# A change to a kernel

A Trainium2 kernel in raw Bass. Each change is traced through the code before it is run; then its result is given, and at the end why.

## The inputs

The reference program's inputs, by name, type and shape:

~~~text
x: float32 [128, 64, 256]
cond_256: float32 [128, 64]
L0_cond_weight: float32 [256]
L0_cond_bias: float32 [256]
L0_cond_lin_w: float32 [256, 64]
L0_cond_lin_b: float32 [256]
L1_cond_attn_gamma_w: float32 [256, 64]
L1_cond_attn_beta_w: float32 [256, 64]
L1_cond_W_q: float32 [256, 256]
L1_cond_W_k: float32 [256, 256]
L1_cond_W_v: float32 [256, 256]
L1_cond_W_o: float32 [256, 256]
L1_cond_attn_alpha_w: float32 [256, 64]
L1_cond_ffn_gamma_w: float32 [256, 64]
L1_cond_ffn_beta_w: float32 [256, 64]
L1_cond_gate_w: float32 [1024, 256]
L1_cond_hidden_w: float32 [1024, 256]
L1_cond_out_w: float32 [256, 1024]
L1_cond_out_b: float32 [256]
L1_cond_ffn_alpha_w: float32 [256, 64]
~~~

## The kernel

This version passes the check below. Parts that the changes do not touch are left out, as marked.

~~~python
from contextlib import ExitStack
import concourse.bass as bass
from concourse import mybir
ALU = mybir.AluOpType
ACT = mybir.ActivationFunctionType
F32 = mybir.dt.float32
F32R = mybir.dt.float32r
AX_X = mybir.AxisListType.X
P = 128
BATCH, SEQ, D = 128, 64, 256
HEADS, DH, HID, COND = 16, 16, 1024, 64
TOKENS = BATCH * SEQ
KT = D // P
HT = HID // P
BLK = 512
TILES = BLK // P
NBLK = TOKENS // BLK
PART = BLK // 2
PSEQ = PART // SEQ
NPART = 2 * NBLK
# ... lines 21 to 24 left out
ROOT_D = D ** -0.5
LN_EPS, RMS_EPS = 1e-5, 1e-6
SHIFT, A_GAMMA, A_BETA, A_ALPHA, F_GAMMA, F_BETA, F_ALPHA = range(7)
WQ, WK, WV, WO = range(4)
LN_W, LN_B, LIN_B, OUT_B = range(4)
RES = 5
FFN_AT = 12
# ... lines 32 to 40 stand in the diff
        def sb(name, shape, dt=F32):
            return ctx.enter_context(nc.sbuf_tensor(name, shape, dt))
        def sem(name):
            return ctx.enter_context(nc.semaphore(name))
        psum = ctx.enter_context(nc.psum_tensor("psum", [P, 8, BLK], F32))
        bank = [psum[:, i] for i in range(8)]
        gate_bank, hidden_bank, y_bank = bank[0], bank[1], bank[2]
# ... lines 48 to 52 left out
        vecs = sb("vecs", [P, 4, KT])
# ... lines 54 to 65 left out
        x_res = sb("x_res", [P, RES, KT, BLK])
# ... lines 67 to 71 left out
        squares_a = sb("squares_a", [P, KT, PART])
        square_sum_a = sb("square_sum_a", [P, PART])
        square_mean = sb("square_mean", [P, 4])
        mean_sq = sb("mean_sq", [P, 4])
        normed_a = sb("normed_a", [P, KT, PART])
        xn_hi = sb("xn_hi", [P, KT, PART], F32R)
        xn_lo = sb("xn_lo", [P, KT, PART], F32R)
        q_heads = sb("q_heads", [P, 2, KT, PSEQ, SEQ])
        w_raw = sb("w_raw", [P, 4 * KT * D])
        k_heads = sb("k_heads", [P, 2, KT, PSEQ, 2 * SEQ])
        v_diag = sb("v_diag", [P, 2, PSEQ, 2 * NC, VW])
# ... lines 83 to 87 left out
        att_hi = sb("att_hi", [P, 2, PART], F32R)
        att_lo = sb("att_lo", [P, 2, PART], F32R)
        gated_a = sb("gated_a", [P, KT, PART])
        squares_f = sb("squares_f", [P, KT, PART])
        square_sum_f = sb("square_sum_f", [P, PART])
        normed_f = sb("normed_f", [P, KT, PART])
        xf_hi = [sb(f"xf_hi{i}", [P, KT, PART], F32R) for i in range(2)]
        xf_lo = [sb(f"xf_lo{i}", [P, KT, PART], F32R) for i in range(2)]
        tanh = sb("tanh", [P, BLK])
        late = sb("late", [P, 4 * BLK])
        prod_hi = [sb(f"prod_hi{i}", [P, 3 * PART], F32R) for i in range(2)]
# ... lines 99 to 105 stand in the diff
        half_loaded, rest_loaded = sem("half_loaded"), sem("rest_loaded")
        ffn_loaded = sem("ffn_loaded")
        x_loaded = [sem(f"x_loaded{i}") for i in range(2)]
        stored = [sem(f"stored{i}") for i in range(RES)]
        consts_set, v_cleared, zeros_made = sem("consts_set"), sem("v_cleared"), sem("zeros_made")
        w_hi_made, w_lo_made, pairs_made = sem("w_hi_made"), sem("w_lo_made"), sem("pairs_made")
        ffn_hi_made, ffn_lo_made = sem("ffn_hi_made"), sem("ffn_lo_made")
        mod_mm, mod_out, shift_made = sem("mod_mm"), sem("mod_out"), sem("shift_made")
        stats_made, merged, var_made, rstd_made = sem("stats_made"), sem("merged"), sem("var_made"), sem("rstd_made")
        x_normed, x_turned, res_made = sem("x_normed"), sem("x_turned"), sem("res_made")
        squared_a, sq_sum_a, squared_f, sq_sum_f = sem("squared_a"), sem("sq_sum_a"), sem("squared_f"), sem("sq_sum_f")
        ms_mm, ms_read, ms_out = sem("ms_mm"), sem("ms_read"), sem("ms_out")
        inv_made, inv_spread = sem("inv_made"), sem("inv_spread")
        gamma_a, scaled_a, xn_a = sem("gamma_a"), sem("scaled_a"), sem("xn_a")
        hi_a, lo_a = sem("hi_a"), sem("lo_a")
        k_mm, k_out, q_mm, q_out, v_mm, v_out = (sem("k_mm"), sem("k_out"), sem("q_mm"), sem("q_out"),
                                                 sem("v_mm"), sem("v_out"))
        scored, least_made = sem("scored"), sem("least_made")
        scores_read, exp_made = sem("scores_read"), sem("exp_made")
        sum_made, inv_sum_made, probs_made = sem("sum_made"), sem("inv_sum_made"), sem("probs_made")
        probs_turned, probsT_out, attended = sem("probs_turned"), sem("probsT_out"), sem("attended")
        att_hi_made, att_lo_made, wo_mm = sem("att_hi_made"), sem("att_lo_made"), sem("wo_mm")
        gated_a_made, resid_made = sem("gated_a_made"), sem("resid_made")
        gamma_f, scaled_f, xn_f = sem("gamma_f"), sem("scaled_f"), sem("xn_f")
        hi_f, lo_f = sem("hi_f"), sem("lo_f")
# ... lines 131 to 136 stand in the diff
        def is_seq(g):
            return 0 <= g < BATCH
        def is_step(f):
            return 0 <= f < FFN_STEPS
        def wide(g):
            return g < FFN_AT and g % 2 == 0
# ... lines 143 to 149 stand in the diff
            return mod[:, row, :, m * PSEQ:(m + 1) * PSEQ].unsqueeze(3).broadcast_to([P, KT, PSEQ, SEQ])
        def kt_mod(row, kt, m):
            return mod[:, row, kt, m * PSEQ:(m + 1) * PSEQ].unsqueeze(2).broadcast_to([P, PSEQ, SEQ])
        def by_seq(ap):
            return ap.rearrange("p (s t) -> p s t", t=SEQ)
        def kt_by_seq(ap):
            return ap.rearrange("p k (s t) -> p k s t", t=SEQ)
        def res_part(m):
            return x_res[:, m // 2 % RES, :, m % 2 * PART:(m % 2 + 1) * PART]
        def proj_bank(w, m):
            return y_bank if m == 0 and w in (WQ, WV) else work
        def by_kt(ap):
            return ap.rearrange("p (k c) -> p k c", k=KT)
        def mod_bank(i, width):
            return bank[(0, 2, 3, 4)[i // 4]][:, i % 4 * P:i % 4 * P + width]
        def split_cols(w, i):
            return w[:, i].rearrange("p k d -> p (k d)")
        def raw_weight(i):
            return w_raw[:, i * KT * D:(i + 1) * KT * D]
# ... lines 169 to 175 stand in the diff
                sp.dma_start(xin[b % 2][:], x[b * BLK:(b + 1) * BLK, :].rearrange("(t p) d -> p t d", p=P)
                             ).then_inc(x_loaded[b % 2], 16)
            def load_half(i):
                sp.dma_start(xin[0][:, 2 * i:2 * i + 2], x[i * PART:(i + 1) * PART, :].rearrange("(t p) d -> p t d", p=P)
                             ).then_inc(half_loaded if i == 0 else x_loaded[0], 16)
            def load_mod(first, last, signal):
                sp.dma_start(mod_stage[:, first * D:last * D].rearrange("p (w d) -> p w d", d=D),
                             mod_w[first:last].rearrange("w c d -> c w d")).then_inc(signal, 16)
            def store(m):
                sp.wait_ge(y_made, m + 1)
                sp.dma_start(out_t.rearrange("(k p) c -> p k c", p=P)[:, :, m * PART:(m + 1) * PART], res_part(m)
                             ).then_inc(stored[m // 2 % RES], 16)
            sp.dma_start(cond_sb[0:COND, 0:BATCH], cond_t).then_inc(mod_loaded, 16)
            load_mod(SHIFT, A_BETA, mod_loaded)
            load_half(0)
            sp.dma_start(ident[:], identity).then_inc(loaded, 16)
            sp.dma_start(vecs[:], feat_vecs).then_inc(loaded, 16)
            sp.dma_start(mask[:], head_mask).then_inc(loaded, 16)
            load_half(1)
            load_mod(A_BETA, F_ALPHA + 1, rest_loaded)
            sp.dma_start(w_raw[:].rearrange("p (w k d) -> p w k d", w=4, k=KT),
                         attn_w.rearrange("w (k p) d -> p w k d", p=P)).then_inc(attn_loaded, 16)
            load_x(1)
            for i, w in enumerate((gate_w, hidden_w)):
                sp.dma_start(ffn_raw[i].rearrange("p (k h) -> p k h", k=KT),
# ... lines 201 to 217 stand in the diff
                pe.matmul(out, stat_hi, mov_hi, start=first, stop=False)
                pe.matmul(out, stat_hi, mov_lo, start=False, stop=False)
                return pe.matmul(out, stat_lo, mov_hi, start=False, stop=last)
            def modulation(first, rows):
                for i in range(first * KT, (first + rows) * KT):
                    row, kt = i // KT, i % KT
                    mm = pe.matmul(mod_bank(i, P), mod_stage[:, row * D + kt * P:row * D + (kt + 1) * P],
                                   cond_sb[0:COND, 0:BATCH], start=True, stop=True)
                mm.then_inc(mod_mm, 1)
            def norm_bank_read(j, grp):
                if j == 0 and is_part(grp + 2):
                    pe.wait_ge(res_made, 2 * (grp + 2) + 2)
                if j == 1 and is_group(grp):
                    pe.wait_ge(ms_read, grp + 3)
                if j == 2 and is_part(grp + 2):
                    pe.wait_ge(scaled_a, grp + 3)
                if j == 2 and is_part(grp - 2):
                    pe.wait_ge(scaled_f, grp - 1)
            def norm_bank_free(s):
                norm_bank_read(norm_step(s - 1), (s - 1) // PSEQ)
                if s - FFN_AT >= 1:
                    pe.wait_ge(prod_made, min(s - FFN_AT, FFN_STEPS))
            def turn_x(m):
                pe.wait_ge(x_normed, m + 1)
                for i in range(2):
                    for kt in range(KT):
                        mm = pe.transpose(norm_bank[:, kt * PART + i * P:kt * PART + (i + 1) * P],
                                          xin[m // 2 % 2][:, m % 2 * 2 + i, kt * P:(kt + 1) * P], ident[:])
                mm.then_inc(x_turned, 1)
            def turn_squares(grp):
                if is_part(grp + 2):
# ... lines 249 to 251 left out
                if is_part(grp - 2):
# ... lines 253 to 256 left out
            def spread_inverses(grp):
                pe.wait_ge(inv_made, grp + 3)
                cols = norm_cols(grp, 1)
                for i in range(cols.start, cols.stop):
                    mm = pe.transpose(norm_bank[:, i * P:(i + 1) * P], mean_sq[:, i:i + 1].broadcast_to([P, P]),
                                      ident[:])
                mm.then_inc(inv_spread, 1)
            def project(w, m):
                out = proj_bank(w, m)
                for mt in range(KT):
                    for kt in range(KT):
                        mm = three_pass(out[:, mt * PART:(mt + 1) * PART], w_hi[:, w, kt, mt * P:(mt + 1) * P],
                                        w_lo[:, w, kt, mt * P:(mt + 1) * P], xn_hi[:, kt], xn_lo[:, kt],
                                        kt == 0, kt == KT - 1)
                return mm
            def keys(m):
                if m == 0:
                    pe.wait_ge(w_lo_made, 4)
                pe.wait_ge(lo_a, m + 1)
                if m >= 3:
                    pe.wait_ge(gated_a_made, m - 2)
                elif m == 2:
                    pe.wait_ge(v_out, m)
                elif m == 1:
                    pe.wait_ge(k_out, m)
                project(WK, m).then_inc(k_mm, 1)
            def queries(m):
                if m >= 1:
                    pe.wait_ge(k_out, m + 1)
                project(WQ, m).then_inc(q_mm, 1)
            def values(m):
                pe.wait_ge(q_out, m + 1)
                for t in range(2):
                    tok = slice(t * P, (t + 1) * P)
                    for kt in range(KT):
                        mm = three_pass(proj_bank(WV, m)[:, t * D:(t + 1) * D], xn_hi[:, kt, tok], xn_lo[:, kt, tok],
                                        w_hi[:, WV, kt], w_lo[:, WV, kt], kt == 0, kt == KT - 1)
                mm.then_inc(v_mm, 1)
            def attention_out(m):
                pe.wait_ge(att_lo_made, m + 1)
                pe.wait_ge(v_out, min(m + 3, NPART))
                if m + 3 > NPART:
                    pe.wait_ge(gated_a_made, m)
                for mt in range(KT):
                    for hh in range(2):
                        mm = three_pass(work[:, mt * PART:(mt + 1) * PART], w_hi[:, WO, hh, mt * P:(mt + 1) * P],
                                        w_lo[:, WO, hh, mt * P:(mt + 1) * P], att_hi[:, hh], att_lo[:, hh],
                                        hh == 0, hh == 1)
                mm.then_inc(wo_mm, 1)
            def score_banks_free(s):
                if is_seq(s - 1):
                    pe.wait_ge(scores_read, s)
                if s % PSEQ == 3 and is_part(s // PSEQ - 1):
                    pe.wait_ge(att_lo_made, s // PSEQ)
            def score(g):
                m, j = g // PSEQ, g % PSEQ
# ... lines 313 to 316 left out
                for kt in range(KT):
                    for r in range(4):
                        rows = slice(r * QUAD, (r + 1) * QUAD)
                        mm = pe.matmul(score_bank[r][kt * SEQ:(kt + 1) * SEQ, 0:2 * SEQ], q_heads[rows, m % 2, kt, j],
                                       k_heads[rows, m % 2, kt, j], start=True, stop=True)
                mm.then_inc(scored, 1)
            def turn_probs(g):
# ... lines 324 to 326 left out
                if g + 2 - FFN_AT >= 1:
                    pe.wait_ge(act_made, g + 2 - FFN_AT)
# ... lines 329 to 331 left out
            def times_values(g):
                m, j = g // PSEQ, g % PSEQ
# ... lines 334 to 342 left out
                mm.then_inc(attended, 1)
            def up(out, which, t, m):
                for kt in range(KT):
                    cols = slice(kt * HID + t * P, kt * HID + (t + 1) * P)
                    mm = three_pass(out, ffn_hi[:, which, cols], ffn_lo[:, which, cols], xf_hi[m % 2][:, kt],
                                    xf_lo[m % 2][:, kt], kt == 0, kt == KT - 1)
                return mm
# ... lines 350 to 356 stand in the diff
                    pe.wait_ge(act_made, f)
                if is_seq(f + FFN_AT - 2):
                    pe.wait_ge(probsT_out, f + FFN_AT - 1)
                for u in range(2):
                    mm = up(gate_bank[:, u * PART:(u + 1) * PART], 0, 2 * q + u, m)
                mm.then_inc(gate_mm, 1)
            def hidden(f):
                m, q = f // PSEQ, f % PSEQ
                if f >= 1:
                    pe.wait_ge(prod_made, f)
                norm_bank_read(norm_step(f + FFN_AT), (f + FFN_AT) // PSEQ)
                for u in range(2):
                    mm = up(hidden_bank[:, u * PART:(u + 1) * PART], 1, 2 * q + u, m)
                mm.then_inc(hidden_mm, 1)
# ... lines 371 to 376 stand in the diff
                    pe.wait_ge(gated_f_made, m)
                for mt in range(KT):
                    for u in range(2):
                        cols = slice((2 * q + u) * D + mt * P, (2 * q + u) * D + (mt + 1) * P)
                        tok = slice(u * PART, (u + 1) * PART)
                        out = y_bank[:, mt * PART:(mt + 1) * PART]
                        hi = prod_hi[f % 2][:, tok]
                        if q == 0 and mt == 0 and u == 0:
                            pe.matmul(by_kt(y_bank), ffn_hi[:, 2, cols],
# ... lines 386 to 390 left out
                        mm = pe.matmul(out, ffn_lo[:, 2, cols], hi, start=False,
                                       stop=q == 3 and mt == KT - 1 and u == 1)
                mm.then_inc(out_mm, 1)
# ... lines 394 to 397 left out
            for s in range(FIRST_SLOT, LAST_SLOT):
                grp, j, f = s // PSEQ, s % PSEQ, s - FFN_AT
                if is_seq(s - 2):
                    turn_probs(s - 2)
                score_banks_free(s)
                if is_seq(s - 3):
# ... lines 404 to 415 stand in the diff
                if s == FIRST_SLOT + 2:
                    spread_inverses(grp)
                if s == FIRST_SLOT + 1:
                    pe.wait_ge(rest_loaded, 16)
# ... lines 420 to 435 stand in the diff
                    gate(f)
                    hidden(f)
                if is_step(f - 1):
                    down(f - 1)
        @block.vector
        def _(dve):
# ... lines 442 to 449 left out
            def merge_stats(b, no, tiles=slice(0, TILES)):
                even_mean, odd_mean = stats[:, tiles, 1], stats[:, tiles, 4]
                dve.wait_ge(stats_made, no)
                dve.tensor_tensor(merge[:, 0, tiles], even_mean, odd_mean, ALU.add)
                dve.tensor_tensor(merge[:, 1, tiles], even_mean, odd_mean, ALU.subtract)
                dve.tensor_tensor(merge[:, 2, tiles], stats[:, tiles, 2], stats[:, tiles, 5], ALU.add).then_inc(merged, 1)
                dve.wait_ge(merged, 2 * no - 1)
                dve.tensor_scalar(mean[b % 2][:, tiles], merge[:, 0, tiles], 0.5, None, ALU.mult)
                dve.scalar_tensor_tensor(out=merge[:, 3, tiles], in0=merge[:, 1, tiles], scalar=0.25,
                                         in1=merge[:, 1, tiles], op0=ALU.mult, op1=ALU.mult)
                dve.tensor_scalar(merge[:, 4, tiles], merge[:, 2, tiles], 1.0 / D, LN_EPS, ALU.mult, ALU.add
                                  ).then_inc(merged, 1)
                dve.wait_ge(merged, 2 * no)
                dve.tensor_tensor(rstd[b % 2][:, tiles], merge[:, 3, tiles], merge[:, 4, tiles], ALU.add
# ... lines 464 to 470 left out
            def normalise_half(b, i, no):
                dve.wait_ge(rstd_made, no)
                for t in (2 * i, 2 * i + 1):
                    op = dve.tensor_scalar(xin[b][:, t], xin[b][:, t], mean[b][:, t:t + 1], rstd[b][:, t:t + 1],
                                           ALU.subtract, ALU.mult)
                op.then_inc(x_normed, 1)
            def make_residual(m):
                b = m // 2
# ... lines 479 to 485 stand in the diff
                for kt in range(KT):
                    dve.scalar_tensor_tensor(out=by_seq(res_part(m)[:, kt]), in0=by_seq(norm_bank[:, kt * PART:(kt + 1) * PART]),
                                             scalar=w_sq[:, kt:kt + 1], in1=kt_mod(SHIFT, kt, m),
                                             op0=ALU.mult, op1=ALU.add).then_inc(res_made, 1)
            def find_least(g):
                dve.wait_ge(scored, g + 1)
# ... lines 492 to 502 left out
            def invert_sums(g):
# ... lines 504 to 507 left out
                dve.tensor_reduce(row_sum[g % 2][:], probs[g % 2][:].rearrange("p (h k) -> p h k", k=SEQ), AX_X,
                                  ALU.add).then_inc(sum_made, 1)
# ... lines 510 to 517 left out
            def gate_attention(m):
# ... lines 519 to 523 left out
                dve.tensor_tensor(kt_by_seq(gated_a[:]), kt_by_seq(by_kt(work)), part_mod(A_ALPHA, m), ALU.mult
                                  ).then_inc(gated_a_made, 1)
            def mean_squares_out(grp):
# ... lines 527 to 530 left out
                dve.tensor_reduce(square_mean[:, cols], norm_bank.rearrange("p (n c) -> p n c", c=P)[:, cols], AX_X, ALU.add
                                  ).then_inc(ms_read, 1)
                dve.wait_ge(ms_read, grp + 3)
                dve.tensor_scalar(mean_sq[:, cols], square_mean[:, cols], RMS_EPS, None, ALU.add).then_inc(ms_out, 1)
            def scale_by_rms(normed, first):
                return dve.tensor_tensor(normed[:], normed[:],
                                         norm_bank[:, first:first + PART].unsqueeze(1).broadcast_to([P, KT, PART]),
                                         ALU.mult)
            def scale_a(m):
                dve.wait_ge(inv_spread, m + 1)
                dve.wait_ge(gamma_a, m + 1)
                scale_by_rms(normed_a, 0).then_inc(scaled_a, 1)
            def scale_f(m):
                dve.wait_ge(inv_spread, m + 5)
                dve.wait_ge(gamma_f, m + 1)
                scale_by_rms(normed_f, PART).then_inc(scaled_f, 1)
# ... lines 547 to 550 left out
            def activate(f):
# ... lines 552 to 554 left out
                dve.scalar_tensor_tensor(out=act_gate, in0=tanh[:], scalar=1.0, in1=gate_bank,
                                         op0=ALU.add, op1=ALU.mult).then_inc(act_made, 1)
            def product(f):
                dve.wait_ge(act_made, f + 1)
                dve.wait_ge(hidden_mm, f + 1)
                if f >= 1:
                    dve.wait_ge(prod_lo_made, f)
                dve.tensor_tensor(prod, hidden_bank, act_gate, ALU.mult).then_inc(prod_made, 1)
            def product_lo(f):
                dve.wait_ge(prod_hi_made, f + 1)
                if f >= 2:
# ... lines 566 to 583 stand in the diff
            def split_attention_weights(w):
                dve.wait_ge(w_hi_made, w + 1)
                dve.tensor_tensor(split_cols(w_lo, w), raw_weight(w), split_cols(w_hi, w).bitcast(F32), ALU.subtract
                                  ).then_inc(w_lo_made, 1)
            half_stats(0)
            dve.wait_ge(loaded, 16 * 3)
            dve.tensor_tensor(scaled_bias[:], vecs[:, LN_W], vecs[:, LN_B], ALU.mult).then_inc(shift_made, 1)
            dve.tensor_tensor(w_sq[:], vecs[:, LN_W], vecs[:, LN_W], ALU.mult)
            dve.tensor_tensor(pair[:], mask[:, 0:2], mask[:, 2:4], ALU.add).then_inc(pairs_made, 1)
            dve.wait_ge(shift_made, 1)
            dve.tensor_tensor(shift_vec[:], scaled_bias[:], vecs[:, LN_B], ALU.add).then_inc(shift_made, 1)
# ... lines 595 to 597 left out
            for kt in range(KT):
                op = dve.tensor_scalar(mod[:, SHIFT, kt], mod[:, SHIFT, kt], vecs[:, LN_W, kt:kt + 1],
                                       shift_vec[:, kt:kt + 1], ALU.mult, ALU.add)
            op.then_inc(shift_made, 1)
            half_stats(1)
            for s in range(FIRST_SLOT, LAST_SLOT):
                grp, j, f = s // PSEQ, s % PSEQ, s - FFN_AT
                if is_step(f - 1):
                    product_lo(f - 1)
                if is_seq(s):
# ... lines 608 to 625 stand in the diff
                    gate_attention(grp - 1)
                if s == FIRST_SLOT + 1:
                    normalise_half(0, 1, 2)
                    split_attention_weights(WQ)
                    split_attention_weights(WK)
                if s == FIRST_SLOT + 2:
                    split_attention_weights(WV)
                    split_attention_weights(WO)
                if s == FIRST_SLOT + 4:
# ... lines 635 to 637 left out
                if s == FIRST_SLOT + 6:
                    normalise_half(1, 0, 3)
                    normalise_half(1, 1, 3)
                if is_step(f):
                    activate(f)
                if is_seq(s):
                    invert_sums(s)
                if is_step(f):
                    product(f)
                if grp % 2 == 0 and 2 <= (grp + 4) // 2 < NBLK:
# ... lines 648 to 654 stand in the diff
            def square_a(m):
                act.wait_ge(res_made, 2 * m + 2)
                if m >= 1:
                    act.wait_ge(sq_sum_a, m)
                act.activation(squares_a[:], res_part(m), ACT.Square, scale=ROOT_D).then_inc(squared_a, 1)
            def square_f(m):
                act.wait_ge(resid_made, m + 1)
                if m >= 1:
                    act.wait_ge(sq_sum_f, m)
                act.activation(squares_f[:], res_part(m), ACT.Square, scale=ROOT_D).then_inc(squared_f, 1)
            def split_hi_a(m):
                act.wait_ge(xn_a, m + 1)
                if m >= 1:
                    act.wait_ge(v_mm, m)
                act.activation(xn_hi[:], normed_a[:], ACT.Copy).then_inc(hi_a, 1)
            def split_hi_f(m):
                act.wait_ge(xn_f, m + 1)
                if m >= 2:
                    act.wait_ge(hidden_mm, PSEQ * (m - 1))
                act.activation(xf_hi[m % 2][:], normed_f[:], ACT.Copy).then_inc(hi_f, 1)
            def keys_out(m):
                act.wait_ge(k_mm, m + 1)
                if m >= 2:
                    act.wait_ge(scored, PSEQ * (m - 1))
                for a in range(2):
                    op = act.activation(k_heads[:, m % 2, :, :, a * SEQ:(a + 1) * SEQ], kt_by_seq(by_kt(work)),
                                        ACT.Copy, scale=pair[:, a:a + 1])
                op.then_inc(k_out, 1)
            def queries_out(m):
                act.wait_ge(q_mm, m + 1)
                if m >= 2:
                    act.wait_ge(scored, PSEQ * (m - 1))
                act.activation(q_heads[:, m % 2].rearrange("p k s t -> p (k s t)"), proj_bank(WQ, m), ACT.Copy, scale=-SCALE
                               ).then_inc(q_out, 1)
            def values_out(m):
                act.wait_ge(v_mm, m + 1)
                if m >= 2:
                    act.wait_ge(attended, PSEQ * (m - 1))
                for s in range(2):
                    for ho in range(2):
                        src = proj_bank(WV, m)[s * HALF:(s + 1) * HALF].rearrange("p (t c w) -> p t c w", t=2, w=VW)
                        dst = v_diag[ho * HALF:(ho + 1) * HALF, m % 2].rearrange("p (t s) c w -> p t s c w", s=2)
                        op = act.activation(dst[:, :, s, :, ho * DH:(ho + 1) * DH],
                                            src[:, :, :, ho * DH:(ho + 1) * DH], ACT.Copy)
                op.then_inc(v_out, 1)
            def exponentials(g):
# ... lines 701 to 705 left out
                if g % PSEQ == 2 and is_part(g // PSEQ - 1):
                    act.wait_ge(att_lo_made, g // PSEQ)
# ... lines 708 to 718 left out
            def attended_hi(m):
                g = PSEQ * (m + 1) + 2
                act.wait_ge(attended, PSEQ * (m + 1))
# ... lines 722 to 727 left out
                act.wait_ge(gate_mm, f + 1)
                if f >= 1:
                    act.wait_ge(act_made, f)
                act.activation(tanh[:], gate_bank, ACT.Tanh, scale=0.5).then_inc(tanh_made, 1)
            def product_hi(f):
                act.wait_ge(prod_made, f + 1)
                if f >= 2:
                    act.wait_ge(out_mm, f - 1)
                act.activation(prod_hi[f % 2][:, 0:BLK], prod, ACT.Copy).then_inc(prod_hi_made, 1)
            def split_ffn_weights(c):
                if c % 8 == 0:
                    act.wait_ge(ffn_loaded, 32 + 2 * c)
                act.activation(ffn_cols(ffn_hi, c), raw_cols(c), ACT.Copy,
                               scale=1.0 if c < 8 else 0.5).then_inc(ffn_hi_made, 1)
            def mod_rows(rows, first):
                width = (rows.stop - rows.start) * KT * P
                act.activation(mod[:, rows].rearrange("p w k s -> p (w k s)"), mod_bank(first, width), ACT.Copy
                               ).then_inc(mod_out, 1)
            def split_attention_weights():
                act.wait_ge(attn_loaded, 16)
                for w in (WQ, WK, WV, WO):
                    act.activation(split_cols(w_hi, w), raw_weight(w), ACT.Copy).then_inc(w_hi_made, 1)
# ... lines 750 to 753 left out
            for kt in range(KT):
                op = act.activation(mod[:, SHIFT, kt], mod_bank(kt, P), ACT.Tanh, bias=vecs[:, LIN_B, kt:kt + 1])
            op.then_inc(mod_out, 1)
            mod_rows(slice(A_GAMMA, A_GAMMA + 1), 2)
            act.wait_ge(v_cleared, 1)
            act.activation(prod_hi[0][:, BLK:], v_diag[:].rearrange("p a s c w -> p (a s c w)")[:, 0:PART], ACT.Copy
                           ).then_inc(zeros_made, 1)
            act.wait_ge(pairs_made, 1)
            for s in range(FIRST_SLOT, LAST_SLOT):
# ... lines 763 to 773 stand in the diff
                    act.wait_ge(mod_mm, 2)
# ... lines 775 to 781 stand in the diff
                if s == FIRST_SLOT + 3:
                    act.wait_ge(mod_mm, 3)
                    act.activation(mod[:, F_GAMMA:F_BETA + 1].rearrange("p w k s -> p (w k s)"),
                                   mod_bank(8, 4 * P), ACT.Copy)
# ... lines 786 to 804 stand in the diff
                    if s >= 0:
                        split_ffn_weights(c)
        @block.gpsimd
        def _(pool):
            def token_rstd(b):
                pool.wait_ge(var_made, b + 2)
                pool.tensor_tensor(rstd[b % 2][:], rstd[b % 2][:], minus_half[:], ALU.pow).then_inc(rstd_made, 1)
# ... lines 812 to 821 left out
            def sum_squares_a(m):
# ... lines 823 to 825 left out
                pool.tensor_tensor(square_sum_a[:], squares_a[:, 0], squares_a[:, 1], ALU.add).then_inc(sq_sum_a, 1)
            def sum_squares_f(m):
# ... lines 828 to 830 left out
                pool.tensor_tensor(square_sum_f[:], squares_f[:, 0], squares_f[:, 1], ALU.add).then_inc(sq_sum_f, 1)
            def apply_gamma_a(m):
# ... lines 833 to 837 left out
                pool.tensor_tensor(kt_by_seq(normed_a[:]), kt_by_seq(res_part(m)), part_mod(A_GAMMA, m), ALU.mult
                                   ).then_inc(gamma_a, 1)
            def apply_beta_a(m):
                if m == 0:
                    pool.wait_ge(mod_out, 3)
                pool.wait_ge(scaled_a, m + 1)
                pool.tensor_tensor(kt_by_seq(normed_a[:]), kt_by_seq(normed_a[:]), part_mod(A_BETA, m), ALU.add
                                   ).then_inc(xn_a, 1)
# ... lines 846 to 848 left out
            def apply_gamma_f(m):
# ... lines 850 to 854 left out
                pool.tensor_tensor(kt_by_seq(normed_f[:]), kt_by_seq(res_part(m)), part_mod(F_GAMMA, m), ALU.mult
                                   ).then_inc(gamma_f, 1)
            def apply_beta_f(m):
                pool.wait_ge(scaled_f, m + 1)
                pool.tensor_tensor(kt_by_seq(normed_f[:]), kt_by_seq(normed_f[:]), part_mod(F_BETA, m), ALU.add
                                   ).then_inc(xn_f, 1)
            def normalise_tokens(b, t):
                if t == 0:
                    pool.wait_ge(rstd_made, b + 2)
                op = pool.tensor_scalar(xin[b % 2][:, t], xin[b % 2][:, t], mean[b % 2][:, t:t + 1],
                                        rstd[b % 2][:, t:t + 1], ALU.subtract, ALU.mult)
                if t % 2 == 1:
                    op.then_inc(x_normed, 1)
            def normalise_probs(g):
                pool.wait_ge(inv_sum_made, g + 1)
                by_head = probs[g % 2][:].rearrange("p (h k) -> p h k", k=SEQ)
                pool.tensor_tensor(by_head, by_head, inv_sum[g % 2][:].unsqueeze(2).broadcast_to([P, 8, SEQ]), ALU.mult
                                   ).then_inc(probs_made, 1)
            def add_attention(m):
                pool.wait_ge(gated_a_made, m + 1)
                pool.tensor_tensor(res_part(m), res_part(m), gated_a[:], ALU.add).then_inc(resid_made, 1)
            def add_ffn(m):
                pool.wait_ge(gated_f_made, m + 1)
                pool.tensor_tensor(res_part(m), res_part(m), gated_f, ALU.add).then_inc(y_made, 1)
            pool.memset(warm[:], 1.0 / D)
            pool.memset(minus_half[:], -0.5).then_inc(consts_set, 1)
            pool.memset(v_diag[:], 0.0).then_inc(v_cleared, 1)
            pool.wait_ge(consts_set, 1)
            half_rstd(0)
            for s in range(FIRST_SLOT, LAST_SLOT):
                grp, j, f = s // PSEQ, s % PSEQ, s - FFN_AT
# ... lines 886 to 891 stand in the diff
                if j == 0 and is_part(grp + 2):
                    sum_squares_a(grp + 2)
                    if s == FIRST_SLOT:
                        half_rstd(1)
                    apply_gamma_a(grp + 2)
                if j == 0 and is_part(grp - 2):
                    apply_gamma_f(grp - 2)
                if j == 1 and is_group(grp):
# ... lines 900 to 906 stand in the diff
                if j == 0 and grp % 2 == 1 and 1 <= (grp + 3) // 2 < NBLK:
                    token_rstd((grp + 3) // 2)
                if grp % 2 == 1 and 2 <= (grp + 3) // 2 < NBLK:
# ... lines 910 to 916 stand in the diff
    import concourse.bacc as bacc
    from concourse import mybir as mb
    from concourse.bass_utils import run_bass_kernel_spmd
    a = {k: np.asarray(v) for k, v in inputs.items()}
    f = {k[len("L1_cond_"):]: v for k, v in a.items() if k.startswith("L1_cond_")}
    by_partition = lambda v: v.reshape(KT, P).T
# ... lines 923 to 928 left out
    arrays = {
        "x": a["x"].reshape(TOKENS, D),
# ... lines 931 to 937 left out
        "out_w": f["out_w"].T,
# ... lines 939 to 947 left out
    args.append(nc.dram_tensor("out_t_dram", (D, TOKENS), F32, kind="ExternalOutput").ap())
# ... lines 949 to 952 left out
~~~

## The check

Each version is built for the chip and then run in the instruction-level simulator with its race detector on. The run must end, and the outputs must be finite and agree with the reference within bounds. A version can fail by a data race, a semaphore race, a deadlock, NaN or inf, wrong values, a read of memory that it has not written, or a refusal by the build. The simulator fills memory that was never written with NaN and refuses most reads of bytes that still belong to an earlier tile.

## Change 1, to the kernel above

~~~diff
--- before.py
+++ after.py
@@ -32,9 +32,9 @@
 FIRST_SLOT = -8
 FFN_STEPS = 4 * NPART
 LAST_SLOT = FFN_AT + FFN_STEPS + 2
-WCHUNK = 12
-SPLITS = {-4: (0, 1), -3: (2,), -2: (3,), 0: (4,), 1: (5,), 2: (6,), 3: (7,), 4: (8,), 5: (9,), 6: (10,), 7: (11,)}
-OUT_W_AT = -1
+SPLITS = {-4: (0, 2), -3: (4,), -2: (6,), 1: (5,), 3: (7,), 6: (8,), 9: (1,), 11: (3,), 12: (9,), 13: (10,), 14: (11,)}
+SPLIT_ORDER = [c for chunks in SPLITS.values() for c in chunks]
+OUT_W_AT = -3
 QUAD = 32
 def conditioned_block(nc, x, cond_t, mod_w, feat_vecs, attn_w, gate_w, hidden_w, out_w, identity, head_mask, out_t):
     with ExitStack() as ctx:
@@ -99,7 +99,7 @@
         prod_lo = [sb(f"prod_lo{i}", [P, BLK], F32R) for i in range(2)]
         gated_f = late[:, 0:KT * PART].rearrange("p (k c) -> p k c", k=KT)
         prod, act_gate = late[:, 2 * BLK:3 * BLK], late[:, 3 * BLK:4 * BLK]
-        ffn_raw = [x_res[:, 3:5].rearrange("p b k c -> p (b k c)"), late[:]]
+        ffn_raw = [x_res[:, 3:5].rearrange("p b k c -> p (b k c)"), late[:], w_raw[:]]
         mod_stage = k_heads[0:COND].rearrange("p a b c d -> p (a b c d)")
         cond_sb = probs[0]
         loaded, mod_loaded, attn_loaded = sem("loaded"), sem("mod_loaded"), sem("attn_loaded")
@@ -131,6 +131,7 @@
         gate_mm, tanh_made, act_made, hidden_mm = sem("gate_mm"), sem("tanh_made"), sem("act_made"), sem("hidden_mm")
         prod_made, prod_hi_made, prod_lo_made = sem("prod_made"), sem("prod_hi_made"), sem("prod_lo_made")
         out_mm, gated_f_made, y_made = sem("out_mm"), sem("gated_f_made"), sem("y_made")
+        last_gated, last_made = sem("last_gated"), sem("last_made")
         block = ctx.enter_context(nc.Block())
         def is_part(m):
             return 0 <= m < NPART
@@ -143,7 +144,9 @@
         def is_group(grp):
             return is_part(grp + 2) or is_part(grp - 2)
         def norm_step(s):
-            return 3 if s == -2 else 2 if s == -1 else s % PSEQ
+            return 3 if s in (-2, -1) else s % PSEQ
+        def split_no(c):
+            return SPLIT_ORDER.index(c) + 1
         def norm_cols(grp, n):
             return slice(0 if is_part(grp + 2) else 2 * n, 4 * n if is_part(grp - 2) else 2 * n)
         def part_mod(row, m):
@@ -169,7 +172,7 @@
         def ffn_cols(w, c):
             return w[:].rearrange("p w c -> p (w c)")[:, c * BLK:(c + 1) * BLK]
         def raw_cols(c):
-            return ffn_raw[c // 4 % 2][:, c % 4 * BLK:(c % 4 + 1) * BLK]
+            return ffn_raw[c // 4][:, c % 4 * BLK:(c % 4 + 1) * BLK]
         @block.sync
         def _(sp):
             def load_x(b):
@@ -201,17 +204,21 @@
                              w.rearrange("(k p) h -> p k h", p=P)).then_inc(ffn_loaded, 16)
             for s in range(FIRST_SLOT, LAST_SLOT):
                 if s == OUT_W_AT:
-                    sp.wait_ge(ffn_lo_made, 4)
-                    sp.dma_start(ffn_raw[0].rearrange("p (t d) -> p t d", t=HT),
+                    sp.wait_ge(w_lo_made, 4)
+                    sp.dma_start(ffn_raw[2].rearrange("p (t d) -> p t d", t=HT),
                                  out_w.rearrange("(t p) d -> p t d", p=P)).then_inc(ffn_loaded, 16)
                 if (s + 4) % (2 * PSEQ) == 0 and (s + 4) // (2 * PSEQ) + 2 < NBLK:
                     sp.wait_ge(x_turned, (s + 4) // PSEQ + 2)
                     load_x((s + 4) // (2 * PSEQ) + 2)
                 m = (s - FFN_AT - PSEQ - 1) // PSEQ
-                if (s - FFN_AT - 1) % PSEQ == 0 and is_part(m):
+                if (s - FFN_AT - 1) % PSEQ == 0 and 0 <= m < NPART - 1:
                     store(m)
+            for kt in range(KT):
+                sp.wait_ge(last_made, kt + 1)
+                sp.dma_start(out_t[kt * P:(kt + 1) * P, TOKENS - PART:TOKENS], res_part(NPART - 1)[:, kt]
+                             ).then_inc(stored[(NBLK - 1) % RES], 16)
             for i in range(RES):
-                sp.wait_ge(stored[i], 16 * KT * len(range(i, NBLK, RES)))
+                sp.wait_ge(stored[i], 16 * (KT * len(range(i, NBLK, RES)) + (i == (NBLK - 1) % RES)))
         @block.tensor
         def _(pe):
             def three_pass(out, stat_hi, stat_lo, mov_hi, mov_lo, first, last):
@@ -350,7 +357,9 @@
             def gate(f):
                 m, q = f // PSEQ, f % PSEQ
                 if f == 0:
-                    pe.wait_ge(ffn_lo_made, WCHUNK)
+                    pe.wait_ge(ffn_lo_made, split_no(6))
+                if f == 2:
+                    pe.wait_ge(ffn_lo_made, split_no(3))
                 if q == 0:
                     pe.wait_ge(lo_f, m + 1)
                 if f >= 1:
@@ -371,6 +380,8 @@
             def down(f):
                 m, q = f // PSEQ, f % PSEQ
                 pe.wait_ge(prod_lo_made, f + 1)
+                if f < PSEQ:
+                    pe.wait_ge(ffn_lo_made, split_no(8 + f))
                 if f == 0:
                     pe.wait_ge(zeros_made, 1)
                 if q == 0 and m >= 1:
@@ -404,12 +415,18 @@
                     times_values(s - 3)
                 if is_seq(s):
                     score(s)
+                if s == 0:
+                    spread_inverses(-1)
+                    values(0)
+                    norm_bank_read(2, -1)
+                if s == 1:
+                    keys(1)
                 norm_bank_free(s)
                 if j == 0 and is_part(grp + 2):
                     turn_x(grp + 2)
-                if norm_step(s) == 1 and is_group(grp) and s >= 0:
+                if j == 1 and is_group(grp) and s >= 0:
                     turn_squares(grp)
-                if norm_step(s) == 2 and is_group(grp) and s >= -4:
+                if j == 2 and is_group(grp) and s >= 0:
                     spread_inverses(grp)
                 if s == FIRST_SLOT + 1:
                     turn_squares(grp)
@@ -420,16 +437,18 @@
                     modulation(A_BETA, 2)
                 if s == FIRST_SLOT + 2:
                     modulation(F_GAMMA, 3)
-                if s == 0:
-                    values(0)
-                if j == 0 and is_part(grp + 1):
+                if j == 0 and is_part(grp + 1) and grp != 0:
                     keys(grp + 1)
-                if j == 1 and is_part(grp + 1):
+                if j == 1 and is_part(grp + 1) and grp != 0:
                     queries(grp + 1)
                 if s == FIRST_SLOT + 5:
                     turn_squares(grp)
-                if j == 2 and 1 <= grp + 1 < NPART:
+                if j == 2 and 2 <= grp + 1 < NPART:
                     values(grp + 1)
+                if s == 2:
+                    queries(1)
+                if s == 3:
+                    values(1)
                 if j == 3 and is_part(grp - 1):
                     attention_out(grp - 1)
                 if is_step(f):
@@ -479,7 +498,7 @@
                 if m == 0:
                     dve.wait_ge(shift_made, 3)
                 if b == 3:
-                    dve.wait_ge(ffn_lo_made, WCHUNK)
+                    dve.wait_ge(ffn_lo_made, split_no(3))
                 if m % 2 == 0 and b >= RES:
                     dve.wait_ge(stored[b % RES], 16 * 2 * (b // RES))
                 dve.wait_ge(x_turned, m + 1)
@@ -566,18 +585,28 @@
                     dve.wait_ge(out_mm, f - 1)
                 dve.tensor_tensor(prod_lo[f % 2][:], prod, prod_hi[f % 2][:, 0:BLK].bitcast(F32), ALU.subtract
                                   ).then_inc(prod_lo_made, 1)
+            def gate_part(m, mt):
+                return dve.scalar_tensor_tensor(out=by_seq(gated_f[:, mt]),
+                                                in0=by_seq(y_bank[:, mt * PART:(mt + 1) * PART]),
+                                                scalar=vecs[:, OUT_B, mt:mt + 1], in1=kt_mod(F_ALPHA, mt, m),
+                                                op0=ALU.add, op1=ALU.mult)
             def gate_ffn(m):
                 dve.wait_ge(out_mm, PSEQ * (m + 1))
                 if m >= 1:
                     dve.wait_ge(y_made, m)
                 for mt in range(KT):
-                    op = dve.scalar_tensor_tensor(out=by_seq(gated_f[:, mt]),
-                                                  in0=by_seq(y_bank[:, mt * PART:(mt + 1) * PART]),
-                                                  scalar=vecs[:, OUT_B, mt:mt + 1], in1=kt_mod(F_ALPHA, mt, m),
-                                                  op0=ALU.add, op1=ALU.mult)
+                    op = gate_part(m, mt)
                 op.then_inc(gated_f_made, 1)
+            def finish_last(m):
+                dve.wait_ge(out_mm, PSEQ * (m + 1))
+                dve.wait_ge(y_made, m)
+                for mt in range(KT):
+                    gate_part(m, mt).then_inc(last_gated, 1)
+                    dve.wait_ge(last_gated, mt + 1)
+                    dve.tensor_tensor(res_part(m)[:, mt], res_part(m)[:, mt], gated_f[:, mt], ALU.add
+                                      ).then_inc(last_made, 1)
             def split_ffn_weights(c):
-                dve.wait_ge(ffn_hi_made, c + 1)
+                dve.wait_ge(ffn_hi_made, split_no(c))
                 dve.scalar_tensor_tensor(out=ffn_cols(ffn_lo, c), in0=raw_cols(c), scalar=1.0 if c < 8 else 0.5,
                                          in1=ffn_cols(ffn_hi, c).bitcast(F32), op0=ALU.mult, op1=ALU.subtract
                                          ).then_inc(ffn_lo_made, 1)
@@ -608,18 +637,24 @@
                     find_least(s)
                     if wide(s):
                         centre(s)
+                if s == FIRST_SLOT + 2:
+                    scale_a(0)
+                if s == 0:
+                    scale_a(1)
                 if j == 0 and is_part(grp + 2):
                     make_residual(grp + 2)
                 if j == 1 and is_group(grp):
                     mean_squares_out(grp)
-                if norm_step(s) == 2 and is_part(grp + 2):
+                if j == 2 and s >= 0 and is_part(grp + 2):
                     scale_a(grp + 2)
                 if j == 2 and is_part(grp - 1):
                     attended_lo(grp - 1)
                 if j == 2 and is_part(grp - 2):
                     scale_f(grp - 2)
-                if j == 1 and is_part(grp - 4):
+                if j == 1 and 0 <= grp - 4 < NPART - 1:
                     gate_ffn(grp - 4)
+                if j == 1 and grp - 4 == NPART - 1:
+                    finish_last(grp - 4)
                 if j == 3 and is_part(grp - 2):
                     ffn_split_lo(grp - 2)
                 if j == 3 and is_part(grp - 1):
@@ -648,7 +683,7 @@
                     token_stats((grp + 4) // 2, j)
                     if j == 3:
                         merge_stats((grp + 4) // 2, (grp + 4) // 2 + 2)
-                for c in SPLITS.get(s, ()):
+                for c in SPLITS.get(s if s < 0 else s - 1, ()) if s != 0 else ():
                     split_ffn_weights(c)
         @block.scalar
         def _(act):
@@ -763,11 +798,9 @@
                 grp, j, f = s // PSEQ, s % PSEQ, s - FFN_AT
                 if is_seq(s - 2):
                     probs_out(s - 2)
-                if s == 0:
-                    split_hi_a(1)
                 if j == 0 and is_part(grp - 2):
                     square_f(grp - 2)
-                if j == 0 and is_part(grp + 2):
+                if j == 0 and is_part(grp + 2) and s != 0:
                     square_a(grp + 2)
                 if s == FIRST_SLOT:
                     split_attention_weights()
@@ -775,7 +808,7 @@
                     mod_rows(slice(A_BETA, A_ALPHA + 1), 4)
                 if j == 2 and is_part(grp - 1):
                     attended_hi(grp - 1)
-                if j == 3 and is_part(grp + 2) and s != -1:
+                if j == 3 and is_part(grp + 2) and s not in (-1, 3):
                     split_hi_a(grp + 2)
                 if j == 3 and is_part(grp - 2):
                     split_hi_f(grp - 2)
@@ -786,19 +819,29 @@
                     mod_rows(slice(F_ALPHA, F_ALPHA + 1), 12)
                 if is_seq(s):
                     exponentials(s)
+                if s == 3:
+                    split_hi_a(2)
                 if is_step(f):
                     half_tanh(f)
                 if s == 0:
+                    split_hi_a(1)
                     values_out(0)
+                    square_a(2)
                 for c in SPLITS.get(s, ()):
                     if s < 0:
                         split_ffn_weights(c)
-                if j == 0 and is_part(grp + 1):
+                if j == 0 and is_part(grp + 1) and grp != 0:
                     keys_out(grp + 1)
-                if j == 1 and is_part(grp + 1):
+                if j == 1 and is_part(grp + 1) and grp != 0:
                     queries_out(grp + 1)
-                if j == 2 and 1 <= grp + 1 < NPART:
+                if j == 2 and 2 <= grp + 1 < NPART:
                     values_out(grp + 1)
+                if s == 1:
+                    keys_out(1)
+                if s == 2:
+                    queries_out(1)
+                if s == 3:
+                    values_out(1)
                 if is_step(f):
                     product_hi(f)
                 for c in SPLITS.get(s, ()):
@@ -886,6 +929,7 @@
                 if is_seq(s - 1):
                     normalise_probs(s - 1)
                 if s == 0:
+                    apply_beta_a(1)
                     split_lo_a(1)
                 if j == 0 and is_part(grp - 2):
                     sum_squares_f(grp - 2)
@@ -900,7 +944,7 @@
                     inverse_rms(grp)
                 if j == 2 and is_part(grp - 2):
                     apply_beta_f(grp - 2)
-                if norm_step(s) == 2 and is_part(grp + 2):
+                if j == 2 and is_part(grp + 2) and s != -2:
                     apply_beta_a(grp + 2)
                 if j == 3 and is_part(grp + 2) and s != -1:
                     split_lo_a(grp + 2)
@@ -910,7 +954,7 @@
                     normalise_tokens((grp + 3) // 2, j)
                 if j == 3 and is_part(grp - 1):
                     add_attention(grp - 1)
-                if j == 1 and is_part(grp - 4):
+                if j == 1 and 0 <= grp - 4 < NPART - 1:
                     add_ffn(grp - 4)
 def kernel(**inputs):
     import numpy as np
~~~

### Trace

1. Diff in order.
 - `SPLITS` reorders the twelve weight chunks. `OUT_W_AT` moves from -1 to -3.
 - `ffn_raw` gets a third member, `w_raw`, and `raw_cols` indexes it by `c // 4`.
 - New semaphores are `last_gated` and `last_made`. `norm_step(-1)` becomes 3, and `split_no` is new.
 - sync: the `out_w` load waits on `w_lo_made` 4 in place of `ffn_lo_made` 4, and still increments `ffn_loaded`. The last store is split in two.
 - tensor: `gate` and `down` wait per chunk. Part 1's spread, keys, queries and values move to slots 0 to 3.
 - vector: `make_residual` gets a new bound, `gate_part` and `finish_last` appear, `scale_a(0)` and `scale_a(1)` get explicit slots, and splits at s >= 0 shift by one slot.
 - scalar and gpsimd: `square_a(2)`, `split_hi_a(1)`, `split_hi_a(2)`, the part 1 copies and `apply_beta_a(1)` move.

2. Chunk numbering. The order is 0,2,4,6,5,7,8,1,3,9,10,11, so `split_no` gives 6→4, 3→9, 8→7, 9→10, 10→11, 11→12. `gate(0)` reads columns 0-255 (chunk 0) and 1024-1279 (chunk 2), and `hidden(0)` reads chunks 4 and 6; count 4 covers them. `gate(1)` stays in the same chunks. `gate(2)` and `hidden(2)` need 1,3 and 5,7; count 9 covers them. `down(f)` with q=f reads chunk 8+f, which matches `split_no(8 + f)`.

3. Can a chunk wait hang? ScalarE makes chunk 11 hi at slot 14 and VectorE makes its lo at slot 15, because `SPLITS.get(s - 1)` is used there. `down(3)` stands in slot 16. Chunk 9 is lo at slot 13 and is needed by `down(1)` in slot 14. `gate(2)` in slot 14 needs chunk 3, lo at slot 12. Every producer stands earlier.

4. Raw bytes. `w_raw` is 4*2*256 = 2048 columns, as is `out_w` with 8 tiles of 256. Is it overwritten too soon? `w_lo_made` 4 follows VectorE's last read, and VectorE waited `w_hi_made` 4, so ScalarE's reads are done too. Chunks 1 and 3 sit in `x_res` blocks 3 and 4. Block 3 is first written by `make_residual(6)` at slot 16 behind `split_no(3)` = 9, and block 4 comes later on the same queue. `late` holds chunks 4 to 7, all split by slot 4; `act_gate` is first written at slot 12. These close.

5. `ffn_loaded`. sync issues gate_w and hidden_w, each `.then_inc(ffn_loaded, 16)`. At slot -4 it waits `x_turned` 2 and loads x block 2. At slot -3 it now runs `sp.wait_ge(w_lo_made, 4)` and issues out_w with `.then_inc(ffn_loaded, 16)`. ScalarE's split waits `32 + 2 * c`: 32 at c=0 and 48 at c=8. The wait for 48 takes all three loads. The wait for 32 is meant to mean gate_w plus hidden_w.

6. Can out_w contribute to that 32? In the old order `ffn_lo_made` 4 came only after ScalarE had passed `ffn_loaded` 32 at chunk 0, so the third DMA could not be in flight. Now `w_lo_made` 4 comes from VectorE at slots -7 and -6. It depends on `attn_loaded` 16 and `w_hi_made`, made by ScalarE at slot -8. ScalarE's 32 wait stands in slot -4, after all of that. Nothing in this chain consumes `ffn_loaded`.

7. Could `x_turned` 2 supply the missing order? `turn_x(1)` runs on TensorE at slot -4 and waits `x_normed` 2, which `normalise_half(0, 1, 2)` signals at VectorE slot -7. `norm_bank_free(-4)` calls `norm_bank_read(3, ...)`, which has no branch for 3, and -4 - 12 is below 1. Earlier TensorE work is `turn_x(0)`, modulation, and `turn_squares` and `spread_inverses` for part 0, which need nothing of ScalarE's later than slot -8. `keys(0)` comes after `turn_x(1)`. No printed line orders ScalarE's chunk 0 wait before the out_w issue.

8. Does issue on one queue close it? The Trainium skill's DMA page says completion is not FIFO per issuing engine, and that two DMAs in flight sharing one semaphore can fill each other's count, so an intermediate value does not tell which data landed. Here 16 from gate_w, 15 from hidden_w and 1 from out_w meet 32 with part of `late` missing. The other loads fit that rule: `half_loaded` is apart from `x_loaded[0]`, and `rest_loaded` from `mod_loaded`. So this wait can be met by different increments.

9. Part 1 in slots 0 to 3. TensorE slot 0 runs `score(0)`, `spread_inverses(-1)` (`inv_made` 2), `values(0)` (`q_out` 1), then waits `scaled_a` 2. VectorE's `scale_a(1)` follows `find_least(0)`, which needs the score already issued. gpsimd's `apply_beta_a(1)` and ScalarE's `split_hi_a(1)` (`v_mm` 1) follow. `make_residual(2)` needs `turn_x(2)`, which stands after the `scaled_a` wait. `square_a(2)` follows `values_out(0)` and needs only the residual. No cycle shows.

10. Later pieces. `keys(1)` waits `lo_a` 2 and `k_out` 1; `queries(1)` waits `k_out` 2; `values(1)` waits `q_out` 2 in slot 3. ScalarE at slot 3 runs `split_hi_a(2)` needing `v_mm` 2, then `values_out(1)`. `keys(2)` in slot 4 waits `v_out` 2. `score(4)` comes after part 1's keys and queries have been issued. The `work` bank is read before each rewrite.

11. Tail. `store` covers m 0..30, the last at slot 137. `finish_last(31)` runs at slot 141, below `LAST_SLOT` 142, with `y_made` 31 guarding `gated_f` and `last_gated` 1 then 2 guarding the same-engine read. `stored[0]` collects seven stores plus two halves, 9*16 = 144, against 16*(2*4+1) = 144. The counts agree.

12. Weighing. Chunk order, raw buffer reuse, the reordered start and the tail close on their waits. The `ffn_loaded` 32 wait does not: its third increment became concurrent when the guard changed to `w_lo_made`. The possible early read of `late` or `x_res` is the same fault's effect on data; the semaphore itself is met first. The forecast is a semaphore race on `ffn_loaded`.

Verdict before the run: it fails with a semaphore race (chance of passing: 24 in 100).

### Result

The version failed with a semaphore race.

~~~text
SemaphoreRace: Activation (I-14771) waits for semaphore $105 ffn_loaded >= 32, which can be met by SP (I-62) (incremented it to 16), SP (I-63) (incremented it to 32) and also by SP (I-63) (incremented it to 32), SP (I-67) (incremented it to 48): on hardware the wait may pass after either.
~~~

## Trying a fix

Steps 5 to 8 found it: I-62 and I-63 are the gate_w and hidden_w loads, I-67 is out_w, and I-14771 is ScalarE's chunk 0 wait for 32. The out_w issue needs the order after both counted loads that ffn_lo_made 4 gave before.

~~~diff
--- before.py
+++ after.py
@@ -206,4 +206,5 @@
                 if s == OUT_W_AT:
                     sp.wait_ge(w_lo_made, 4)
+                    sp.wait_ge(ffn_loaded, 32)
                     sp.dma_start(ffn_raw[2].rearrange("p (t d) -> p t d", t=HT),
                                  out_w.rearrange("(t p) d -> p t d", p=P)).then_inc(ffn_loaded, 16)
~~~

The out_w increment now follows both increments that the wait for 32 counts, so it cannot stand in for either; the wait for 48 still takes all three. Both loads are issued before the new wait and nothing they need comes later on sync, so no deadlock arises. The main risk is a second fault in the reordered start or tail, which the first message could hide; the counts traced there close. Chance of passing: 84 in 100.

The patched version passed the check.

The pass confirms that ordering the out_w issue after both counted loads closes the race, and no second fault showed; the patched version was not run on a chip. The patch cures the fault and keeps the rest of the change. It gives up the overlap of the out_w load with the gate_w and hidden_w loads. A semaphore of its own for out_w would be another place to mend.

## Why change 1 failed

An increment that a wait does not count is safe when it is ordered after the wait, or after the increments that the wait counted. By the Trainium skill's DMA page, issue order on one queue gives neither. The old guard, `sp.wait_ge(ffn_lo_made, 4)`, gave the first, since it lay behind ScalarE's chunk 0 wait.

A chip could be harmed: ScalarE could split raw weights not yet landed, from `x_res` or `late`. Not run on a chip.

The trace in hindsight. The forecast was right, and by the real cause. Steps 6 to 8 decided it.

Step 9 is false in "needs only the residual": `square_a(2)` waits `res_made` 6 and also `act.wait_ge(sq_sum_a, m)`, that is 2. Part 1's sum is issued on gpsimd in slot -4, so no cycle follows.

The failure settles the `ffn_loaded` doubt. The patched version keeps the chunk order, `w_raw` reuse, the reordered start and the split tail, so its pass supports steps 3, 4, 10 and 11 and the conclusion of step 9, in the simulator only.

To carry over. When a DMA's guard is changed so that it may issue earlier, check each wait below the total on the semaphore it increments: the old guard may have been what kept that DMA out of an earlier count.
